# A change to a kernel

A Trainium2 kernel in raw Bass. Each change is traced through the code before it is run; then its result is given, and at the end why.

## The reference

~~~python
import numpy as np
import jax
import jax.numpy as jnp
def _softmax(x, axis=-1):
    return jax.nn.softmax(x, axis=axis)
def _gelu(x):
    return jax.nn.gelu(x, approximate=True)
def _silu(x):
    return jax.nn.silu(x)
def _sigmoid(x):
    return jax.nn.sigmoid(x)
def _layernorm(x, axis=-1, eps=1e-05):
    m = jnp.mean(x, axis=axis, keepdims=True)
    v = jnp.var(x, axis=axis, keepdims=True)
    return (x - m) / jnp.sqrt(v + eps)
def _scatter_add(tgt, idx, src, axis=0):
    return tgt.at[idx].add(src)
def _segment_sum(src, seg, n):
    return jax.ops.segment_sum(src, seg, n)
kernel_name = 'mk_adj_resnorm_d1_adj_r2_49085e'
def setup_inputs(seed: int=0):
    np.random.seed(seed)
    _w = jnp.asarray
    def _rec_inputs():
        import jax
        import jax.numpy as jnp
        _gk = jax.random.key(seed)
        x = -0.0006008 + 1.001 * jax.random.normal(jax.random.fold_in(_gk, 1), (8192, 128), jnp.float32)
        _a = jax.random.bernoulli(jax.random.fold_in(_gk, 2), 0.000976562, (8192, 8192))
        _a = jnp.logical_or(_a, jnp.eye(8192, dtype=bool))
        _af = _a.astype(jnp.float32)
        _af = _af * jax.random.uniform(jax.random.fold_in(_gk, 3), (8192, 8192), jnp.float32, 0.05, 1)
        adj = _af
        return (x, adj)
    x, adj = _rec_inputs()
    def _L0_gnn_setup():
        import jax, jax.numpy as jnp
        import numpy as np
        N = 5000
        F = 128
        key = jax.random.key(seed)
        k1, k2 = jax.random.split(key)
        x = jax.random.normal(k1, (N, F), dtype=jnp.float32)
        A = jax.random.uniform(k2, (N, N), dtype=jnp.float32)
        W = jnp.ones((F,), dtype=jnp.float32)
        return {'input': x, 'A': A, 'W': W}
    _L0_gnn_all = _L0_gnn_setup()
    _L0_gnn_in = {k: v for k, v in _L0_gnn_all.items() if k in ('W',)}
    del _L0_gnn_all
    return {'x': x, 'adj': adj, 'L0_gnn_W': _L0_gnn_in['W']}
def reference(x, adj, L0_gnn_W):
    import jax
    import jax.numpy as jnp
    def _L0_gnn_ref(input, A, W):
        import jax, jax.numpy as jnp
        import numpy as np
        N = 5000
        F = 128
        hidden = input * W
        return A @ hidden
    x = _layernorm(x + _L0_gnn_ref(x, adj, L0_gnn_W), axis=-1)
    return x
_drawn_inputs = setup_inputs
def setup_inputs(seed=0):
    import zlib
    import numpy as np
    out = dict(_drawn_inputs(seed))
    spreads = {'L0_gnn_W': (1.0, 0.2)}
    factors = {}
    for name, (base, spread) in spreads.items():
        noise = np.random.default_rng([zlib.crc32(name.encode()), seed]).standard_normal(out[name].shape)
        drawn = base * np.exp(spread * noise) if base else spread * noise
        out[name] = jnp.asarray(drawn.astype(out[name].dtype))
    for name, factor in factors.items():
        out[name] = (out[name] * factor).astype(out[name].dtype)
    return out
~~~

## The kernel

This version passes the check below.

~~~python
from contextlib import ExitStack
import concourse.bass as bass
from concourse import mybir
F32 = mybir.dt.float32
F32R = mybir.dt.float32r
ALU = mybir.AluOpType
ACT = mybir.ActivationFunctionType
P = 128
ROWS = 512
CHUNKS = 4
RING = 4
EPS = 1e-5
COPY_AFTER = 3
TURN_AFTER = 1
STATS_AFTER = 6
SQRT_AFTER = 8
NORM_AFTER = 10
STORE_AFTER = 15
def resnorm_program(nc, x, adj, w, ident, out):
    _, NC, F = x.shape
    TILES = adj.shape[0]
    TPG = NC // CHUNKS
    GROUPS = TILES // TPG
    BLOCKS = ROWS // P
    LAPS = TPG // RING
    assert F == P and TPG % RING == 0 and GROUPS * ROWS == NC * P
    with ExitStack() as ctx:
        def sb(name, shape, dt=F32):
            return ctx.enter_context(nc.sbuf_tensor(name, shape, dt))
        def sem(name):
            return ctx.enter_context(nc.semaphore(name))
        x_sb = sb("x_sb", [P, NC, F])
        h_hi = sb("h_hi", [P, NC, F], F32R)
        h_lo = sb("h_lo", [P, NC, F], F32R)
        h_full = sb("h_full", [P, 2, CHUNKS, F])
        w_sb = sb("w_sb", [P, F])
        ident_sb = sb("ident_sb", [P, P])
        raw = sb("raw", [P, RING, CHUNKS, ROWS])
        a_hi = sb("a_hi", [P, RING, CHUNKS, ROWS], F32R)
        a_lo = sb("a_lo", [P, RING, CHUNKS, ROWS], F32R)
        yT = sb("yT", [P, ROWS])
        z = sb("z", [P, BLOCKS, F])
        stats = sb("stats", [P, BLOCKS, 6])
        mean = sb("mean", [P, BLOCKS])
        gap = sb("gap", [P, BLOCKS])
        within = sb("within", [P, BLOCKS])
        var = sb("var", [P, BLOCKS])
        root = sb("root", [P, BLOCKS])
        rstd0 = sb("rstd0", [P, BLOCKS])
        newton = sb("newton", [P, BLOCKS])
        rstd = sb("rstd", [P, BLOCKS])
        o_sb = sb("o_sb", [P, BLOCKS, F])
        sums = ctx.enter_context(nc.psum_tensor("sums", [P, 2, ROWS], F32))
        turned = ctx.enter_context(nc.psum_tensor("turned", [P, BLOCKS, F], F32))
        consts_loaded = sem("consts_loaded")
        x_loaded = [sem(f"x_loaded{i}") for i in range(2)]
        tile_loaded = [sem(f"tile_loaded{s}") for s in range(RING)]
        h_made = sem("h_made")
        h_hi_made = sem("h_hi_made")
        h_lo_made = sem("h_lo_made")
        hi_made = sem("hi_made")
        lo_made = sem("lo_made")
        tile_used = sem("tile_used")
        sums_copied = sem("sums_copied")
        sums_turned = sem("sums_turned")
        z_made = sem("z_made")
        vec_step = sem("vec_step")
        var_made = sem("var_made")
        root_made = sem("root_made")
        rows_made = sem("rows_made")
        rows_stored = sem("rows_stored")
        STATS_STEPS = 1 + BLOCKS + 6
        VEC_STEPS = STATS_STEPS + 5
        block = ctx.enter_context(nc.Block())
        @block.sync
        def _(sp):
            def load(g, k):
                slot = k % RING
                sp.dma_start(raw[:, slot], adj[g * TPG + k]).then_inc(tile_loaded[slot], 16)
            def store(g):
                sp.wait_ge(rows_made, (g + 1) * BLOCKS)
                sp.dma_start(out[g], o_sb[:, :, :]).then_inc(rows_stored, 16)
            sp.dma_start(w_sb[:, :], w[:, :].to_broadcast([P, F])).then_inc(consts_loaded, 16)
            sp.dma_start(ident_sb[:, :], ident).then_inc(consts_loaded, 16)
            for k in range(TPG):
                cs = slice(k * CHUNKS, (k + 1) * CHUNKS)
                if k >= 2:
                    sp.wait_ge(h_made, k - 1)
                sp.dma_start(x_sb[:, cs], x[:, cs]).then_inc(x_loaded[k % 2], 16)
                if k >= RING:
                    sp.wait_ge(lo_made, k - RING + 1)
                load(0, k)
            with sp.Fori(1, GROUPS) as g:
                for k in range(TPG):
                    sp.wait_ge(lo_made, g * TPG + (k - RING + 1))
                    load(g, k)
                store(g - 1)
            store(GROUPS - 1)
            sp.wait_ge(rows_stored, 16 * GROUPS)
        @block.scalar
        def _(act):
            def split_tile(g, k):
                slot = k % RING
                act.wait_ge(tile_loaded[slot], (g * LAPS + (k // RING + 1)) * 16)
                if not (isinstance(g, int) and g == 0 and k < RING):
                    act.wait_ge(tile_used, g * TPG + (k - RING + 1))
                act.activation(a_hi[:, slot], raw[:, slot], ACT.Copy).then_inc(hi_made, 1)
            def copy_sums(g, bank):
                act.wait_ge(tile_used, (g + 1) * TPG)
                act.activation(yT[:, :], sums[:, bank], ACT.Copy).then_inc(sums_copied, 1)
            def take_root(g):
                act.wait_ge(var_made, g + 1)
                act.activation(root[:, :], var[:, :], ACT.Sqrt).then_inc(root_made, 1)
            for k in range(TPG):
                cs = slice(k * CHUNKS, (k + 1) * CHUNKS)
                act.wait_ge(h_made, k + 1)
                act.activation(h_hi[:, cs], h_full[:, k % 2], ACT.Copy).then_inc(h_hi_made, 1)
                split_tile(0, k)
            with act.Fori(1, GROUPS) as g:
                for k in range(TPG):
                    split_tile(g, k)
                    if k == COPY_AFTER:
                        copy_sums(g - 1, (g - 1) % 2)
                    if k == SQRT_AFTER:
                        take_root(g - 1)
            copy_sums(GROUPS - 1, (GROUPS - 1) % 2)
            take_root(GROUPS - 1)
        @block.gpsimd
        def _(pool):
            for k in range(TPG):
                cs = slice(k * CHUNKS, (k + 1) * CHUNKS)
                pool.wait_ge(h_hi_made, k + 1)
                pool.tensor_tensor(h_lo[:, cs], h_full[:, k % 2], h_hi[:, cs].bitcast(F32),
                                   ALU.subtract).then_inc(h_lo_made, 1)
        @block.vector
        def _(vec):
            def split_tile(g, k):
                slot = k % RING
                vec.wait_ge(hi_made, g * TPG + (k + 1))
                vec.tensor_tensor(a_lo[:, slot], raw[:, slot], a_hi[:, slot].bitcast(F32),
                                  ALU.subtract).then_inc(lo_made, 1)
            def residual_and_stats(g):
                done = g * VEC_STEPS
                vec.wait_ge(sums_turned, g + 1)
                vec.tensor_tensor(z[:, :, :], turned[:, :, :], x_sb[:, bass.ds(g * BLOCKS, BLOCKS)],
                                  ALU.add).then_inc(vec_step, 1)
                vec.wait_ge(vec_step, done + 1)
                for b in range(BLOCKS):
                    vec.bn_stats(stats[:, b], z[:, b]).then_inc(vec_step, 1)
                vec.wait_ge(vec_step, done + (1 + BLOCKS))
                vec.tensor_tensor(mean[:, :], stats[:, :, 1], stats[:, :, 4], ALU.add).then_inc(vec_step, 1)
                vec.tensor_tensor(gap[:, :], stats[:, :, 1], stats[:, :, 4], ALU.subtract).then_inc(vec_step, 1)
                vec.tensor_tensor(within[:, :], stats[:, :, 2], stats[:, :, 5], ALU.add).then_inc(vec_step, 1)
                vec.wait_ge(vec_step, done + (4 + BLOCKS))
                vec.tensor_scalar(mean[:, :], mean[:, :], 0.5, None, ALU.mult).then_inc(vec_step, 1)
                vec.tensor_tensor(gap[:, :], gap[:, :], gap[:, :], ALU.mult).then_inc(vec_step, 1)
                vec.tensor_scalar(within[:, :], within[:, :], 1.0 / F, EPS, ALU.mult, ALU.add)\
                   .then_inc(vec_step, 1)
                vec.wait_ge(vec_step, done + (7 + BLOCKS))
                vec.scalar_tensor_tensor(out=var[:, :], in0=gap[:, :], scalar=0.25, in1=within[:, :],
                                         op0=ALU.mult, op1=ALU.add).then_inc(var_made, 1)
            def normalise(g):
                done = g * VEC_STEPS + STATS_STEPS
                vec.wait_ge(root_made, g + 1)
                vec.reciprocal(rstd0[:, :], root[:, :]).then_inc(vec_step, 1)
                vec.wait_ge(vec_step, done + 1)
                vec.tensor_tensor(newton[:, :], rstd0[:, :], rstd0[:, :], ALU.mult).then_inc(vec_step, 1)
                vec.wait_ge(vec_step, done + 2)
                vec.tensor_tensor(newton[:, :], newton[:, :], var[:, :], ALU.mult).then_inc(vec_step, 1)
                vec.wait_ge(vec_step, done + 3)
                vec.tensor_scalar(newton[:, :], newton[:, :], -0.5, 1.5, ALU.mult, ALU.add)\
                   .then_inc(vec_step, 1)
                vec.wait_ge(vec_step, done + 4)
                vec.tensor_tensor(rstd[:, :], rstd0[:, :], newton[:, :], ALU.mult).then_inc(vec_step, 1)
                vec.wait_ge(vec_step, done + 5)
                if not (isinstance(g, int) and g == 0):
                    vec.wait_ge(rows_stored, g * 16)
                for b in range(BLOCKS):
                    vec.tensor_scalar(o_sb[:, b], z[:, b], mean[:, b:b + 1], rstd[:, b:b + 1],
                                      ALU.subtract, ALU.mult).then_inc(rows_made, 1)
            def hidden(k):
                cs = slice(k * CHUNKS, (k + 1) * CHUNKS)
                vec.wait_ge(x_loaded[k % 2], 16 * (k // 2 + 1))
                if k >= 2:
                    vec.wait_ge(h_lo_made, k - 1)
                vec.tensor_tensor(h_full[:, k % 2], x_sb[:, cs],
                                  w_sb[:, :].unsqueeze(1).to_broadcast([P, CHUNKS, F]),
                                  ALU.mult).then_inc(h_made, 1)
            vec.wait_ge(consts_loaded, 32)
            hidden(0)
            for k in range(TPG):
                if k + 1 < TPG:
                    hidden(k + 1)
                split_tile(0, k)
            with vec.Fori(1, GROUPS) as g:
                for k in range(TPG):
                    split_tile(g, k)
                    if k == STATS_AFTER:
                        residual_and_stats(g - 1)
                    if k == NORM_AFTER:
                        normalise(g - 1)
            residual_and_stats(GROUPS - 1)
            normalise(GROUPS - 1)
        @block.tensor
        def _(pe):
            def products(g, k, bank):
                slot = k % RING
                pe.wait_ge(hi_made, g * TPG + (k + 1))
                for c in range(CHUNKS):
                    pe.matmul(sums[:, bank], h_hi[:, k * CHUNKS + c], a_hi[:, slot, c],
                              start=(k == 0 and c == 0), stop=False)
                    pe.matmul(sums[:, bank], h_lo[:, k * CHUNKS + c], a_hi[:, slot, c],
                              start=False, stop=False)
                pe.wait_ge(lo_made, g * TPG + (k + 1))
                for c in range(CHUNKS):
                    mm = pe.matmul(sums[:, bank], h_hi[:, k * CHUNKS + c], a_lo[:, slot, c],
                                   start=False, stop=(k == TPG - 1 and c == CHUNKS - 1))
                mm.then_inc(tile_used, 1)
            def turn(g):
                pe.wait_ge(sums_copied, g + 1)
                for b in range(BLOCKS):
                    t = pe.transpose(turned[:, b], yT[:, b * P:(b + 1) * P], ident_sb[:, :])
                t.then_inc(sums_turned, 1)
            for k in range(TPG):
                pe.wait_ge(h_lo_made, k + 1)
                products(0, k, 0)
            pe.wait_ge(consts_loaded, 32)
            with pe.Fori(1, GROUPS) as g:
                for k in range(TPG):
                    products(g, k, g % 2)
                    if k == TURN_AFTER:
                        turn(g - 1)
            turn(GROUPS - 1)
def kernel(x, adj, L0_gnn_W):
    import numpy as np
    import concourse.bacc as bacc
    from concourse.bass_utils import run_bass_kernel_spmd
    n, f = x.shape
    groups, chunks = n // ROWS, n // P
    arrays = {
        "x_l": np.ascontiguousarray(np.asarray(x).reshape(chunks, P, f).transpose(1, 0, 2)),
        "adj_l": np.ascontiguousarray(
            np.asarray(adj).reshape(groups, ROWS, chunks // CHUNKS, CHUNKS, P).transpose(0, 2, 4, 3, 1)
        ).reshape(groups * chunks // CHUNKS, P, CHUNKS, ROWS),
        "w_l": np.asarray(L0_gnn_W).reshape(1, f),
        "ident_l": np.eye(P, dtype=np.float32),
    }
    nc = bacc.Bacc("TRN2", target_bir_lowering=False, num_devices=1)
    aps = [nc.dram_tensor(name, a.shape, F32, kind="ExternalInput").ap() for name, a in arrays.items()]
    out = nc.dram_tensor("out_l", [groups, P, ROWS // P, f], F32, kind="ExternalOutput").ap()
    resnorm_program(nc, *aps, out)
    r = run_bass_kernel_spmd(nc, [arrays], core_ids=[0])
    return r.results[0]["out_l"].transpose(0, 2, 1, 3).reshape(n, f)
~~~

## The check

Each version is built for the chip and then run in the instruction-level simulator with its race detector on. The run must end, and the outputs must be finite and agree with the reference within bounds. A version can fail by a data race, a semaphore race, a deadlock, NaN or inf, wrong values, a read of memory that it has not written, or a refusal by the build. The simulator fills memory that was never written with NaN and refuses most reads of bytes that still belong to an earlier tile.

## Change 1, to the kernel above

~~~diff
--- before.py
+++ after.py
@@ -30,8 +30,8 @@
         def sem(name):
             return ctx.enter_context(nc.semaphore(name))
         x_sb = sb("x_sb", [P, NC, F])
-        h_hi = sb("h_hi", [P, NC, F], F32R)
-        h_lo = sb("h_lo", [P, NC, F], F32R)
+        h_hi = sb("h_hi", [P, NC, F])
+        h_lo = sb("h_lo", [P, NC, F])
         h_full = sb("h_full", [P, 2, CHUNKS, F])
         w_sb = sb("w_sb", [P, F])
         ident_sb = sb("ident_sb", [P, P])
@@ -88,11 +88,11 @@
                     sp.wait_ge(h_made, k - 1)
                 sp.dma_start(x_sb[:, cs], x[:, cs]).then_inc(x_loaded[k % 2], 16)
                 if k >= RING:
-                    sp.wait_ge(lo_made, k - RING + 1)
+                    sp.wait_ge(tile_used, k - RING + 1)
                 load(0, k)
             with sp.Fori(1, GROUPS) as g:
                 for k in range(TPG):
-                    sp.wait_ge(lo_made, g * TPG + (k - RING + 1))
+                    sp.wait_ge(tile_used, g * TPG + (k - RING + 1))
                     load(g, k)
                 store(g - 1)
             store(GROUPS - 1)
@@ -207,14 +207,9 @@
                 slot = k % RING
                 pe.wait_ge(hi_made, g * TPG + (k + 1))
                 for c in range(CHUNKS):
-                    pe.matmul(sums[:, bank], h_hi[:, k * CHUNKS + c], a_hi[:, slot, c],
-                              start=(k == 0 and c == 0), stop=False)
-                    pe.matmul(sums[:, bank], h_lo[:, k * CHUNKS + c], a_hi[:, slot, c],
-                              start=False, stop=False)
+                    mm = pe.matmul(sums[:, bank], h_hi[:, k * CHUNKS + c], raw[:, slot, c],
+                              start=(k == 0 and c == 0), stop=(k == TPG - 1 and c == CHUNKS - 1))
                 pe.wait_ge(lo_made, g * TPG + (k + 1))
-                for c in range(CHUNKS):
-                    mm = pe.matmul(sums[:, bank], h_hi[:, k * CHUNKS + c], a_lo[:, slot, c],
-                                   start=False, stop=(k == TPG - 1 and c == CHUNKS - 1))
                 mm.then_inc(tile_used, 1)
             def turn(g):
                 pe.wait_ge(sums_copied, g + 1)
~~~

### Trace

1. The diff, hunk by hunk.
- Hunk 1: `h_hi` and `h_lo` change dtype from F32R to F32, with the same shape and 4 bytes per element.
- Hunk 2: SP's two reload waits, before `load(0, k)` and `load(g, k)`, move from `lo_made` to `tile_used`, with the same counts. The buffer is `raw`, slot `k % 4`.
- Hunk 3: `products` keeps one matmul per chunk, `h_hi` against `raw`, into `sums[:, bank]`. The matmuls that read `h_lo`, `a_hi` and `a_lo` go. `pe.wait_ge(lo_made, ...)` stays and now follows the matmul that carries `mm.then_inc(tile_used, 1)`.

2. Constants. NC = 64 and CHUNKS = 4, so TPG = 16. TILES = 256, GROUPS = 16, LAPS = 4. TPG % RING is 0, so the slots run 0..3 and repeat with no seam between groups. Tile number T = 16g + k.

3. Hunk 1: are the values and operands still right? ACT's `act.activation(h_hi[:, cs], h_full[:, k % 2], ACT.Copy)` now copies fp32 to fp32, so `h_hi` equals x·W. Pool's `h_hi[:, cs].bitcast(F32)` is a same-dtype view, and `h_lo` becomes zeros that no matmul reads. The stationary operand `h_hi[:, k * CHUNKS + c]` is [128, 128] F32 and the moving operand `raw[:, slot, c]` is [128, 512] F32, so the dtypes match. The output is 512 fp32 values, one 2 KiB bank, which is the limit the Trainium skill gives in its PSUM page. The SBUF size is unchanged. The full product is formed from h and raw adjacency, with no split needed.

4. Accumulation flags. `start` is true only for k = 0, c = 0, and `stop` only for k = 15, c = 3. One group of 64 matmuls fills each bank, and the two banks alternate by g % 2. Before `products(g+1, 0)` restarts bank (g+1) % 2, PE has run `turn(g-1)`, which waits `sums_copied >= g`, so ACT has already copied that bank out. This holds.

5. Is `raw` written before PE reads it? PE waits `hi_made >= T+1`. ACT increments that after a copy that itself waited `tile_loaded[slot]` at the full multiple of 16. The path is DMA, ACT, PE, so the new read is ordered after its load.

6. Is the reload ordered after PE's read? SP waits `tile_used >= T-3` before loading tile T. That is the completion of the last matmul of tile T-4, and matmuls complete in order. ACT's read of tile T-4 came before `hi_made`, which PE waited on. So both the PE and ACT readers are covered.

7. `raw` has a third reader: VectorE in `vec.tensor_tensor(a_lo[:, slot], raw[:, slot], a_hi[:, slot].bitcast(F32), ...)`, which signals `lo_made`. Does `tile_used` still imply it? Before the change the increment sat on a matmul issued after PE's `wait_ge(lo_made, T+1)`, and SP also waited on `lo_made` directly. Now `mm` is the c = 3 matmul, issued before that wait. The late `mm.then_inc` still attaches to `mm`, whose completion does not depend on the wait behind it. So `tile_used = n` (tile n-1 finished) implies only that PE passed the previous tile's wait, `lo_made >= n-1`, which covers tiles 0..n-2. It falls one tile short.

8. Loop by hand, g = 1, k = 0: SP waits `tile_used >= 16 + (0 - 4 + 1) = 13`, then loads tile 16 into `raw` slot 0. Value 13 means PE finished tile 12, having waited `lo_made >= 12`, which covers tiles 0..11. VectorE's read of tile 12 in slot 0 needs `lo_made >= 13`, and nothing SP has waited on requires that through this path.

9. Could another path close it? In the prologue SP also waits `h_made >= k-1`, the end of `hidden(k-2)`. VectorE issues `hidden(0), hidden(1), split 0, hidden(2), split 1, ...`, so `hidden(k-2)` follows `split_tile(0, k-4)` on the same in-order engine. For k = 4, `h_made >= 3` means `hidden(2)`, after split 0. The prologue is therefore covered by that engine's order. At k = 15, `h_made >= 14` means `hidden(13)`, after split 11 and before split 12. For tile 16 this reaches split 11 only, and tile 12 remains open. PE's prologue wait `h_lo_made >= 13` reaches `hidden(12)`, which is earlier still.

10. A middle trip, g = 5, k = 8: SP waits `tile_used >= 85`, so PE has finished tile 84 and passed `lo_made >= 84` (tiles up to 83). VectorE's read of tile 84 (slot 0) is unordered with the DMA of tile 88. The only other SP waits inside the loop are in `store(g - 1)` at the end of a group: `rows_made >= 4g`, reached after `normalise(g-1)`, which follows `split_tile(g, 10)`. That covers tile 16g+10 but not 16g+12, which the next group's first load needs. At g = 15, k = 15, `tile_used >= 252` leaves tile 251 open in the same way.

11. Is the gap also real in time? Tile 84 is k = 4 of group 5. After k = 6 and k = 10 VectorE runs the statistics and the normalisation, with waits on `sums_turned` and `root_made`, so its splits may lag. PE may run at most to the end of the next tile before its `lo_made` wait holds it. Ordering there rests on speed alone.

12. `a_hi` has the same hole. ACT overwrites `a_hi[:, slot]` for tile T after `tile_used >= T-3`, while VectorE reads `a_hi` of tile T-4 for the subtraction. PE no longer reads `a_hi`. In the loop nothing else orders ACT after that VectorE read, so a second write-after-read pair is open.

13. `a_lo` has no reader left.

14. Deadlock? PE holds for `lo_made`, VectorE needs `hi_made`, and ACT needs the load and `tile_used` four tiles back. `sums_turned` for group g-1 comes at PE's k = 1, ahead of VectorE's k = 6. Every wait is on earlier work. The semaphore counts are unchanged, with one incrementing engine each for `tile_used` and `lo_made`.

15. Weighing. Values, dtypes, banks and progress hold. The fault present on every run is the missing order between VectorE's read of `raw` (tile T-4) and SP's DMA write of tile T in the `Fori` loop, first at tile 16 over tile 12. The matching `a_hi` pair between ACT and VectorE comes with it. The forecast is a data race report. The remaining doubt is whether the detector judges by ordering edges or by actual overlap.

Verdict before the run: it fails with a data race (chance of passing: 8 in 100).

### Result

The version failed with a data race.

~~~text
RaceCondition: Single-core race (core 0)
WRITE(raw) without proper synchronization with prior op READ(raw) which is DVE instruction #27, but this WRITE is only synchronized with DVE instructions through #26. The current op is SDMA packets on HWDGE queue of SP (qSPDynamicHW) engines 0,1,2,3,4,5,6,7,8,9,10,11,12,13,14,15 (#34 on engine 0).
Prior Instruction I-569 : DVE TensorTensor wait:S[hi_made]>=13 out=[dt.float32r@a_lo_set:[[8192, 128], [1, 2048]]] in=[dt.float32@raw_set:[[8192, 128], [1, 2048]], dt.float32@a_hi_set:[[8192, 128], [1, 2048]]] op=AluOpType.subtract  update:S[lo_made]++1
Current Instruction I-126 :  SP DMACopy out=[dt.float32@raw_set:[[8192, 128], [1, 2048]], R64[SP_bcreg0_lo:SP_bcreg0_hi]] in=[dt.float32@adj_l_set:R[SP_tmp_124][[2048, 128], [1, 2048]], R64[SP_bcreg0_lo:SP_bcreg0_hi]] queue=qSPDynamicHW mode=Copy oob_is_err=True cce_op=AluOpType.bypass single_packet=False ant_dge_precooked=True  update:S[tile_loaded0]+=16
~~~

## Trying a fix

Steps 7 to 9 found this: the write is SP's load of tile 16, and DVE #27 is `split_tile(0, 12)`, one past `hidden(13)`, #26. PE must wait for `lo_made` before the matmuls; that also closes step 12's `a_hi` pair, which a wait in SP alone would not.

~~~diff
--- before.py
+++ after.py
@@ -207,8 +207,8 @@
                 slot = k % RING
                 pe.wait_ge(hi_made, g * TPG + (k + 1))
+                pe.wait_ge(lo_made, g * TPG + (k + 1))
                 for c in range(CHUNKS):
                     mm = pe.matmul(sums[:, bank], h_hi[:, k * CHUNKS + c], raw[:, slot, c],
                               start=(k == 0 and c == 0), stop=(k == TPG - 1 and c == CHUNKS - 1))
-                pe.wait_ge(lo_made, g * TPG + (k + 1))
                 mm.then_inc(tile_used, 1)
             def turn(g):
~~~

With the wait first, `tile_used >= T-3` implies `lo_made >= T-3`, so both the reload of `raw` and ACT's rewrite of `a_hi` follow VectorE's read of tile T-4. The new risk is a cycle of waits, but the split of tile T needs only `hi_made` and earlier work, and the turn still comes at k = 1, before the statistics. No count changes. What remains is a fault in the fp32 products of later groups that the race hid. Chance of passing: 93 in 100.

The patched version passed the check.

The run confirms that the order closes the race and hid no second failure; the patched version was not run on a chip. "PE must wait for `lo_made` before the matmuls" is too strong: waiting before c = 3's matmul, or a wait on `lo_made` in SP beside its wait on `tile_used`, would do. The words "which a wait in SP alone would not" are false: ACT writes `a_hi` for tile T only after `tile_loaded` for tile T, and SP would issue that load only after `lo_made >= T-3`, so SP's wait would order ACT too. The patch cures the fault and keeps the fp32 product, but gives up overlap of a tile's matmuls with VectorE's subtraction for it.

## Why change 1 failed

The deciding rule comes from the code: of other engines' work, a completion count proves only what its engine had waited for before that instruction. In the first kernel SP waited on `lo_made` itself before it reloaded `raw`, and ACT was covered twice: the counted matmul stood after PE's wait, and the load that ACT waits for stood after SP's.

On a chip the overlap would be real, but the torn bytes reach only `a_lo`, which no instruction reads any more, so the printed code gives no path to the output (not run).

The trace in hindsight. Steps 7 to 9 decided it.

Step 12 is partly false: "In the loop nothing else orders ACT after that VectorE read". ACT's `take_root` after k = 8 waits `var_made`, which VectorE signals after `split_tile(g, 6)`. So ACT's writes at k = 9 and 10, over tiles k = 5 and 6, are ordered. In the first trip its writes for tiles 16 and 17, over tiles 12 and 13, are ordered too: ACT's last prologue wait, `h_made >= 16`, means `hidden(15)`, which follows split 13. The other positions stay open, and the patched version closes them.

The result settles step 15's doubt: the checker judged by ordering edges.

To carry over. When a matmul that carries a buffer-release count is moved ahead of a wait, or a reload is switched to that count, recount which other engines' reads the count still implies, tile by tile, inside a trip as well as at the loop seam.
